# A change to a kernel

A Trainium2 kernel in Tile for eight cores. Each change is traced through the code before it is run; then its result is given, and at the end why.

## The inputs

From the reference program:

~~~python
kernel_name = 'mk_prb_d1_jaxref_r8_9a3f7e'
_drawn_inputs = setup_float32
def setup_float32(seed: int=0):
    np.random.seed(seed)
    _w = jnp.asarray
    def _L0_attn_setup():
        import jax, jax.numpy as jnp
        import numpy as np
        B, S, E, H = (4, 256, 128, 16)
        D = E // H
        def _split_heads(x):
            b, s, _ = x.shape
            return x.reshape(b, s, H, D).transpose(0, 2, 1, 3)
        key = jax.random.key(0)
        ks = jax.random.split(key, 6)
        scale = 1.0 / np.sqrt(E)
        return {'inputs': jax.random.normal(ks[0], (B, S, E), dtype=jnp.float32), 'Wq': jax.random.normal(ks[1], (E, E), dtype=jnp.float32) * scale, 'bq': jnp.zeros((E,), dtype=jnp.float32), 'Wk': jax.random.normal(ks[2], (E, E), dtype=jnp.float32) * scale, 'bk': jnp.zeros((E,), dtype=jnp.float32), 'Wv': jax.random.normal(ks[3], (E, E), dtype=jnp.float32) * scale, 'bv': jnp.zeros((E,), dtype=jnp.float32), 'Wo': jax.random.normal(ks[4], (E, E), dtype=jnp.float32) * scale, 'bo': jnp.zeros((E,), dtype=jnp.float32)}
    _L0_attn_in = _L0_attn_setup()
    def _L0_ffn_setup():
        import jax, jax.numpy as jnp
        import numpy as np
        TOP_K = 2
        key = jax.random.key(0)
        k0, k1, k2, k3, k4 = jax.random.split(key, 5)
        B, S, D, H, E = (4, 256, 128, 256, 8)
        x = jax.random.normal(k0, (B, S, D), dtype=jnp.float32)
        router_w = jax.random.normal(k1, (E, D), dtype=jnp.float32) * D ** (-0.5)
        w_gate = jax.random.normal(k2, (E, D, H), dtype=jnp.float32) * D ** (-0.5)
        w_up = jax.random.normal(k3, (E, D, H), dtype=jnp.float32) * D ** (-0.5)
        w_down = jax.random.normal(k4, (E, H, D), dtype=jnp.float32) * H ** (-0.5)
        return {'x': x, 'router_w': router_w, 'w_gate': w_gate, 'w_up': w_up, 'w_down': w_down}
    _L0_ffn_in = _L0_ffn_setup()
    _d = {'L0_attn_inputs': _L0_attn_in['inputs'], 'L0_attn_Wq': _L0_attn_in['Wq'], 'L0_attn_bq': _L0_attn_in['bq'], 'L0_attn_Wk': _L0_attn_in['Wk'], 'L0_attn_bk': _L0_attn_in['bk'], 'L0_attn_Wv': _L0_attn_in['Wv'], 'L0_attn_bv': _L0_attn_in['bv'], 'L0_attn_Wo': _L0_attn_in['Wo'], 'L0_attn_bo': _L0_attn_in['bo'], 'L0_ffn_router_w': _L0_ffn_in['router_w'], 'L0_ffn_w_gate': _L0_ffn_in['w_gate'], 'L0_ffn_w_up': _L0_ffn_in['w_up'], 'L0_ffn_w_down': _L0_ffn_in['w_down']}
    _x0 = _d['L0_attn_inputs']
    _d['L0_attn_inputs'] = jax.random.normal(jax.random.fold_in(jax.random.key(0), 1), (4, 1024, 128), dtype=_x0.dtype)
    del _x0
    return _d
def setup_float32(seed=0):
    import zlib
    import numpy as np
    out = dict(_drawn_inputs(seed))
    spreads = {'L0_attn_bq': (0.0, 0.8),
     'L0_attn_bk': (0.0, 0.8),
     'L0_attn_bv': (0.0, 0.1),
     'L0_attn_bo': (0.0, 0.1)}
    factors = {}
    for name, (base, spread) in spreads.items():
        noise = np.random.default_rng([zlib.crc32(name.encode()), seed]).standard_normal(out[name].shape)
        drawn = base * np.exp(spread * noise) if base else spread * noise
        out[name] = jnp.asarray(drawn.astype(out[name].dtype))
    for name, factor in factors.items():
        out[name] = (out[name] * factor).astype(out[name].dtype)
    return out
def setup_inputs():
    return {k: jnp.asarray(v).astype(jnp.bfloat16) for k, v in setup_float32(0).items()}
~~~

## The kernel

This version passes the check below.

~~~python
import concourse.bass as bass
from concourse import mybir
from concourse.libnrt import (
    PhysicalAddress,
    get_dma_mask_from_physical,
    logical_to_physical_core_id,
)
F32 = mybir.dt.float32
BF16 = mybir.dt.bfloat16
I32 = mybir.dt.int32
ALU = mybir.AluOpType
ACT = mybir.ActivationFunctionType
AX = mybir.AxisListType
SAFE_SCORE = 70.0
def input_shard_spec():
    return {"L0_attn_inputs": (("core_a", "core_b"), None, None)}
def _constants(nc, cp):
    ident = cp.tile([128, 128], BF16, name="ident")
    nc.gpsimd.memset(ident[:], 1.0)
    nc.gpsimd.affine_select(
        out=ident[:], in_=ident[:], compare_op=ALU.is_equal, fill=0.0,
        base=0, pattern=[[-1, 128]], channel_multiplier=1,
    )
    scr = cp.tile([128, 2], F32, name="scr")
    nc.gpsimd.memset(scr[:], 1e-5)
    vext = cp.tile([128, 8, 16, 9], BF16, name="vext")
    nc.gpsimd.memset(vext[:], 1.0)
    recv = cp.tile([128, 8, 512], BF16, name="recv")
    nc.gpsimd.memset(recv[:], 0.0)
    return ident, scr, vext, recv
def kernel(tc, ins, outs):
    nc = tc.nc
    out = outs[0]
    x_in = ins["L0_attn_inputs"]
    Wq, Wk, Wv, Wo = (ins["L0_attn_" + n] for n in ("Wq", "Wk", "Wv", "Wo"))
    bq, bk, bv, bo = (ins["L0_attn_" + n] for n in ("bq", "bk", "bv", "bo"))
    rw, wg, wu, wd = (ins["L0_ffn_" + n] for n in ("router_w", "w_gate", "w_up", "w_down"))
    PE, DVE, POOL, SP, ACTE = (
        mybir.EngineType.PE,
        mybir.EngineType.DVE,
        mybir.EngineType.Pool,
        mybir.EngineType.SP,
        mybir.EngineType.Activation,
    )
    INV = 1.0 / (8.0**0.5)
    with (
        tc.sbuf_pool(name="const", bufs=1) as cp,
        tc.sbuf_pool(name="pp", bufs=6) as ppool,
        tc.sbuf_pool(name="hp", bufs=3) as hpool,
        tc.psum_pool(name="ps", bufs=3) as ps,
        tc.psum_pool(name="pw", bufs=1) as pw,
        tc.psum_pool(name="po", bufs=1) as po,
        tc.manual_schedule(),
        tc.collective(
            replica_groups=[list(range(8))], shared_outs=[(consts := _constants(nc, cp))[3][:]], sems=3
        ) as cc,
    ):
        ident, scr, vext, recv = consts
        x_sb = cp.tile([128, 2, 4, 128], BF16, name="x_sb")
        nc.sync.dma_start(out=x_sb[:], in_=x_in[0].rearrange("(h p j) d -> p h j d", h=2, p=128, j=4))
        wqk = cp.tile([128, 2, 128], BF16, name="wqk")
        wg_sb = cp.tile([128, 8, 256], BF16, name="wg_sb")
        nc.sync.dma_start(out=wg_sb[:, 0:2], in_=wg[0:2].rearrange("e d h -> d e h"))
        nc.sync.dma_start(out=wqk[:, 1], in_=Wk[:, :])
        nc.sync.dma_start(out=wqk[:, 0], in_=Wq[:, :])
        bqk = cp.tile([128, 2], BF16, name="bqk")
        nc.scalar.dma_start(out=bqk[:, 0:1], in_=bq[:].unsqueeze(1))
        nc.scalar.dma_start(out=bqk[:, 1:2], in_=bk[:].unsqueeze(1))
        nc.sync.dma_start(out=wg_sb[:, 2:8], in_=wg[2:8].rearrange("e d h -> d e h"))
        wvo = cp.tile([128, 2, 128], BF16, name="wvo")
        nc.sync.dma_start(out=wvo[:, 0], in_=Wv[:, :])
        bvo_bc = cp.tile([128, 2, 128], BF16, name="bvo_bc")
        nc.sync.dma_start(out=bvo_bc[:, 0], in_=bv[:].unsqueeze(0).to_broadcast([128, 128]))
        rw_sb = cp.tile([8, 128], BF16, name="rw_sb")
        nc.sync.dma_start(out=rw_sb[:], in_=rw[:, :])
        wu_sb = cp.tile([128, 8, 256], BF16, name="wu_sb")
        nc.sync.dma_start(out=wu_sb[:], in_=wu[:].rearrange("e d h -> d e h"))
        nc.sync.dma_start(out=bvo_bc[:, 1], in_=bo[:].unsqueeze(0).to_broadcast([128, 128]))
        wd_sb = cp.tile([128, 8, 2, 128], BF16, name="wd_sb")
        nc.sync.dma_start(out=wd_sb[:], in_=wd[:].rearrange("e (c p) d -> p e c d", p=128))
        nc.sync.dma_start(out=wvo[:, 1], in_=Wo[:, :])
        ones = cp.tile([128, 512], BF16, name="ones")
        nc.vector.memset(ones[:], 1.0)
        half = nc.partition_id(engines=[DVE]) % 2
        bcol = cp.tile([128, 2], F32, name="bcol")
        nc.gpsimd.tensor_copy(out=bcol[:], in_=bqk[:])
        nc.scalar.activation(scr[:, 0:1], scr[:, 1:2], ACT.Sqrt)
        idv = ident[:].rearrange("p (g s d) -> p s g d", g=4, s=4)
        km = cp.tile([128, 4], F32, name="km")
        nc.vector.tensor_reduce(out=km[:], in_=idv, axis=AX.XY, op=ALU.add)
        kone = cp.tile([128, 5], F32, name="kone")
        nc.vector.tensor_reduce(out=kone[:, 0:4], in_=idv[:, :, :, 0], axis=AX.X, op=ALU.add)
        nc.vector.tensor_copy(out=kone[:, 4:5], in_=kone[:, 0:1])
        qm = cp.tile([128, 4], F32, name="qm")
        nc.vector.tensor_scalar(
            out=qm[:], in0=kone[:, 1:5], scalar1=-1.0, scalar2=1.0, op0=ALU.mult, op1=ALU.add
        )
        blk = cp.tile([128, 16], F32, name="blk")
        nc.vector.tensor_reduce(
            out=blk[:], in_=ident[:].rearrange("p (h d) -> p h d", d=8), axis=AX.X, op=ALU.add
        )
        warm = ps.tile([128, 2, 512], F32, name="warm", tag="s")
        for i in range(16):
            nc.tensor.matmul(warm[:, i % 2], lhsT=ones[:, 0:128], rhs=ones[:], start=True, stop=True)
        xs = cp.tile([128, 2, 4, 128], BF16, name="xs")
        stats = cp.tile([128, 8, 6], F32, name="stats")
        mv = cp.tile([128, 8, 2], F32, name="mv")
        rstd = cp.tile([128, 8], F32, name="rstd")
        xn = cp.tile([128, 2, 4, 128], BF16, name="xn")
        xnT = cp.tile([128, 2, 512], BF16, name="xnT")
        std = cp.tile([128, 8], F32, name="std")
        def ln_stats(h):
            nc.vector.tensor_copy(out=xs[:, h], in_=x_sb[:, bass.ds(1 - half if h else half, 1)].squeeze(1))
            for j in range(4):
                nc.vector.bn_stats(out=stats[:, 4 * h + j], in_=xs[:, h, j])
            for j in range(4):
                nc.vector.bn_aggr(out=mv[:, 4 * h + j], in_=stats[:, 4 * h + j])
            nc.scalar.activation(
                std[:, 4 * h : 4 * h + 4], mv[:, 4 * h : 4 * h + 4, 1], ACT.Sqrt, bias=scr[:, 1:2]
            )
        def ln_apply(h):
            nc.vector.reciprocal(rstd[:, 4 * h : 4 * h + 4], std[:, 4 * h : 4 * h + 4])
            for j in range(4):
                i = 4 * h + j
                nc.vector.tensor_scalar(
                    out=xn[:, h, j], in0=xs[:, h, j], scalar1=mv[:, i, 0:1], scalar2=rstd[:, i : i + 1],
                    op0=ALU.subtract, op1=ALU.mult,
                )
        ln_stats(0)
        ln_stats(1)
        nc.scalar.activation(scr[:, 0:1], scr[:, 1:2], ACT.Silu)
        ln_apply(0)
        xnTm = xnT[:, 0]
        qc = cp.tile([128, 512], BF16, name="qc")
        kc = cp.tile([128, 2, 512], BF16, name="kc")
        qT = cp.tile([128, 4, 512], BF16, name="qT")
        kT = cp.tile([128, 4, 2, 512], BF16, name="kT")
        sg = cp.tile([128, 16, 512], BF16, name="sg")
        def xtrans(h, pool, tag):
            tp = pool.tile([128, 4, 128], BF16, name="tp", tag=tag)
            for j in range(4):
                nc.tensor.transpose(tp[:, j], xn[:, h, j], ident[:])
            return tp
        def kproj(h, pool, tag):
            w = pool.tile([128, 512], F32, name="w", tag=tag)
            nc.tensor.matmul(w[:], lhsT=wqk[:, 1], rhs=xnT[:, h], start=True, stop=True)
            return w
        def gate_silu(c0):
            gp = ps.tile([128, 2, 512], F32, name="gp", tag="s")
            for c in (c0, c0 + 1):
                nc.tensor.matmul(
                    gp[:, c - c0], lhsT=wg_sb[:, c // 2, (c % 2) * 128 : (c % 2 + 1) * 128], rhs=xnTm,
                    start=True, stop=True,
                )
            nc.scalar.activation(sg[:, c0 : c0 + 2], gp[:], ACT.Silu)
        def kset(eng, s, h):
            eng.tensor_scalar(
                out=kT[:, s, h], in0=kc[:, h], scalar1=km[:, s : s + 1], scalar2=kone[:, s + 1 : s + 2],
                op0=ALU.mult, op1=ALU.add,
            )
        def qset(eng, s):
            eng.tensor_scalar(
                out=qT[:, s], in0=qc[:], scalar1=qm[:, s : s + 1], scalar2=0.0, op0=ALU.mult, op1=ALU.add
            )
        xmT = cp.tile([128, 4, 128], BF16, name="xmT")
        rwT = cp.tile([128, 8], BF16, name="rwT")
        def xtr():
            tr = pw.tile([128, 5, 128], BF16, name="tr", tag="w")
            for j in range(4):
                nc.tensor.transpose(tr[:, j], xs[:, 0, j], ident[:])
            nc.tensor.transpose(tr[:, 4, 0:8], rw_sb[:], ident[0:8, 0:8])
            nc.vector.tensor_copy(out=xmT[:], in_=tr[:, 0:4])
            nc.vector.tensor_copy(out=rwT[:], in_=tr[:, 4, 0:8])
        lgc = cp.tile([128, 5, 8], F32, name="lgc")
        lg = cp.tile([128, 4, 8], F32, name="lg")
        mw = cp.tile([128, 4, 8], F32, name="mw")
        mx8 = cp.tile([128, 4, 8], F32, name="mx8")
        rep = cp.tile([128, 4, 8], F32, name="rep")
        sel = cp.tile([128, 4, 8], F32, name="sel")
        th = cp.tile([128, 4, 8], F32, name="th")
        gs = cp.tile([128, 4], F32, name="gs")
        gate = cp.tile([128, 4, 8], BF16, name="gate")
        def logits():
            w = po.tile([128, 5, 8], F32, name="w", tag="o")
            for j in range(4):
                nc.tensor.matmul(w[:, j], lhsT=xmT[:, j], rhs=rwT[:], start=True, stop=True)
            nc.tensor.matmul(w[:, 4], lhsT=ones[:, 0:128], rhs=rwT[:], start=True, stop=True)
            nc.vector.tensor_copy(out=lgc[:], in_=w[:])
            nc.vector.tensor_tensor(
                out=mw[:], in0=mv[:, 0:4, 0].unsqueeze(2).to_broadcast([128, 4, 8]),
                in1=lgc[:, 4].unsqueeze(1).to_broadcast([128, 4, 8]), op=ALU.mult,
            )
            nc.vector.tensor_tensor(out=lg[:], in0=lgc[:, 0:4], in1=mw[:], op=ALU.subtract)
            nc.vector.tensor_tensor(
                out=lg[:], in0=lg[:], in1=rstd[:, 0:4].unsqueeze(2).to_broadcast([128, 4, 8]), op=ALU.mult
            )
        def gates():
            nc.vector.tensor_scalar(out=th[:], in0=th[:], scalar1=1.0, scalar2=0.5, op0=ALU.add, op1=ALU.mult)
            nc.vector.tensor_tensor(out=th[:], in0=th[:], in1=sel[:], op=ALU.mult)
            nc.vector.reduce_sum(out=gs[:], in_=th[:], axis=AX.X)
            nc.vector.tensor_scalar_add(gs[:], gs[:], 1e-10)
            nc.vector.reciprocal(gs[:], gs[:])
            nc.vector.tensor_tensor(
                out=gate[:], in0=th[:], in1=gs[:].unsqueeze(2).to_broadcast([128, 4, 8]), op=ALU.mult
            )
        tp = xtrans(0, pw, "w")
        nc.vector.tensor_copy(out=xnT[:, 0], in_=tp[:].rearrange("p j t -> p (j t)"))
        ln_apply(1)
        gate_silu(0)
        ko = kproj(0, po, "o")
        gate_silu(2)
        cq = pw.tile([128, 512], F32, name="cq", tag="w")
        nc.tensor.matmul(cq[:], lhsT=wqk[:, 0], rhs=xnTm, start=True, stop=True)
        gate_silu(4)
        nc.vector.tensor_scalar(out=kc[:, 0], in0=ko[:], scalar1=bcol[:, 1:2], scalar2=None, op0=ALU.add)
        nc.vector.tensor_scalar(out=qc[:], in0=cq[:], scalar1=bcol[:, 0:1], scalar2=None, op0=ALU.add)
        tp = xtrans(1, po, "o")
        nc.vector.tensor_copy(out=xnT[:, 1], in_=tp[:].rearrange("p j t -> p (j t)"))
        gate_silu(6)
        xtr()
        ko = kproj(1, pw, "w")
        gate_silu(8)
        logits()
        gate_silu(10)
        nc.scalar.activation(th[:], lg[:], ACT.Tanh, scale=0.5)
        nc.vector.tensor_scalar(out=kc[:, 1], in0=ko[:], scalar1=bcol[:, 1:2], scalar2=None, op0=ALU.add)
        for c0 in (12, 14):
            gate_silu(c0)
        nc.scalar.activation(scr[:, 0:1], scr[:, 1:2], ACT.Exp)
        am = cp.tile([128, 2], F32, name="am")
        for j in range(4):
            nc.vector.max(out=mx8[:, j], in_=lg[:, j])
        nc.vector.tensor_reduce(out=am[:, 0:1], in_=qc[:], axis=AX.X, op=ALU.max, apply_absolute_value=True)
        nc.vector.memset(mx8[:, :, 2:8], 3.0e38)
        nc.vector.tensor_reduce(
            out=am[:, 1:2], in_=kc[:].rearrange("p a b -> p (a b)"), axis=AX.X, op=ALU.max,
            apply_absolute_value=True,
        )
        for j in range(2):
            nc.vector.match_replace(out=rep[:, j], in_to_replace=mx8[:, j], in_values=lg[:, j], imm_value=-3.0e38)
        pr = cp.tile([128, 1], F32, name="pr")
        nc.vector.tensor_tensor(out=pr[:], in0=am[:, 0:1], in1=am[:, 1:2], op=ALU.mult)
        for j in range(2, 4):
            nc.vector.match_replace(out=rep[:, j], in_to_replace=mx8[:, j], in_values=lg[:, j], imm_value=-3.0e38)
        bd_ps = po.tile([1, 16], F32, name="bd_ps", tag="o")
        nc.tensor.matmul(bd_ps[:], lhsT=pr[:], rhs=blk[:], start=True, stop=True)
        bmax = cp.tile([1, 1], F32, name="bmax")
        nc.vector.reduce_max(out=bmax[:], in_=bd_ps[:], axis=AX.X)
        nc.vector.tensor_tensor(out=sel[:], in0=rep[:], in1=lg[:], op=ALU.not_equal)
        okf = cp.tile([1, 1], I32, name="okf")
        nc.vector.tensor_scalar(out=okf[:], in0=bmax[:], scalar1=SAFE_SCORE / INV, scalar2=None, op0=ALU.is_le)
        kset(nc.gpsimd, 0, 0)
        qset(nc.gpsimd, 0)
        kset(nc.gpsimd, 0, 1)
        for s in (1, 2, 3):
            for h in range(2):
                kset(nc.gpsimd, s, h)
            qset(nc.gpsimd, s)
        def vproj(h):
            w = (po if h else pw).tile([128, 512], F32, name="w", tag="o" if h else "w")
            for j in range(4):
                nc.tensor.matmul(
                    w[:, j * 128 : (j + 1) * 128], lhsT=xnT[:, h, j * 128 : (j + 1) * 128], rhs=wvo[:, 0],
                    start=True, stop=True,
                )
            nc.vector.tensor_tensor(
                out=vext[:, 4 * h : 4 * h + 4, :, 0:8],
                in0=w[:].rearrange("p (b h d) -> p b h d", h=16, d=8),
                in1=bvo_bc[:, 0].rearrange("p (h d) -> p h d", d=8).unsqueeze(1).to_broadcast([128, 4, 16, 8]),
                op=ALU.add,
            )
        gT = cp.tile([8, 512], BF16, name="gT")
        gD = nc.dram_tensor("gD", [8, 512], BF16)
        gB = cp.tile([128, 8, 512], BF16, name="gB")
        xge = cp.tile([128, 8, 512], BF16, name="xge")
        xbo = cp.tile([128, 4, 128], F32, name="xbo")
        def gate_bc():
            w = pw.tile([8, 512], F32, name="w", tag="w")
            for j in range(4):
                nc.tensor.matmul(
                    w[:, j * 128 : (j + 1) * 128], lhsT=gate[:, j], rhs=ident[:], start=True, stop=True
                )
            nc.vector.tensor_copy(out=gT[:], in_=w[:])
            nc.sync.dma_start(out=gD[:], in_=gT[:])
            for e in range(0, 8, 4):
                nc.sync.dma_start(
                    out=gB[:, e : e + 4], in_=gD[e : e + 4].unsqueeze(0).to_broadcast([128, 4, 512])
                )
            nc.gpsimd.tensor_tensor(
                out=xbo[:], in0=xs[:, 0], in1=bvo_bc[:, 1].unsqueeze(1).to_broadcast([128, 4, 128]), op=ALU.add
            )
        def scale_x(e):
            nc.vector.tensor_tensor(out=xge[:, e], in0=gB[:, e], in1=xnTm, op=ALU.mult)
        hT = cp.tile([128, 16, 512], BF16, name="hT")
        def up(c):
            w = pw.tile([128, 512], F32, name="w", tag="w")
            nc.tensor.matmul(
                w[:], lhsT=wu_sb[:, c // 2, (c % 2) * 128 : (c % 2 + 1) * 128], rhs=xge[:, c // 2],
                start=True, stop=True,
            )
            nc.vector.tensor_tensor(out=hT[:, c], in0=sg[:, c], in1=w[:], op=ALU.mult)
        res = cp.tile([128, 4, 128], F32, name="res")
        accs = {}
        def down(hf, c):
            if c == 0:
                accs[hf] = pw.tile([128, 2, 128], F32, name="acc", tag="w")
            for j in range(2):
                q0 = (2 * hf + j) * 128
                nc.tensor.matmul(
                    accs[hf][:, j], lhsT=hT[:, c, q0 : q0 + 128], rhs=wd_sb[:, c // 2, c % 2],
                    start=(c == 0 and j == 0), stop=(c == 15 and j == 1), skip_group_check=True,
                )
            if c == 15:
                nc.vector.tensor_tensor(
                    out=res[:, 2 * hf : 2 * hf + 2], in0=accs[hf][:], in1=xbo[:, 2 * hf : 2 * hf + 2], op=ALU.add
                )
        ok = nc.values_load(okf[0:1, 0:1], engines=[PE, DVE], min_val=0, max_val=1)
        with tc.If(ok == 0, preferred_fallthrough_block=False):
            for j in range(4):
                nm = hpool.tile([128, 4, 4, 32], BF16, name="nm")
                nc.vector.memset(nm[:], 0.0)
                for h in range(16):
                    g, s = divmod(h, 4)
                    r = 8 * ((s + 1) % 4)
                    m2 = hpool.tile([128, 2], F32, name="m2")
                    for kk in range(2):
                        sc = pw.tile([128, 512], F32, name="sc", tag="w")
                        nc.tensor.matmul(
                            sc[:],
                            lhsT=qT[32 * g : 32 * g + 32, s, j * 128 : (j + 1) * 128],
                            rhs=kT[32 * g : 32 * g + 32, s, kk],
                            start=True, stop=True,
                        )
                        nc.vector.tensor_reduce(out=m2[:, kk : kk + 1], in_=sc[:], axis=AX.X, op=ALU.max)
                    nc.vector.tensor_reduce(
                        out=nm[:, s, g, r : r + 1], in_=m2[:], axis=AX.X, op=ALU.max, negate=True,
                    )
                nt = pw.tile([128, 4, 128], BF16, name="nt", tag="w")
                for s in range(4):
                    nc.tensor.transpose(nt[:, s], nm[:, s].rearrange("p g c -> p (g c)"), ident[:])
                nc.vector.tensor_tensor(
                    out=qT[:, :, j * 128 : (j + 1) * 128], in0=qT[:, :, j * 128 : (j + 1) * 128],
                    in1=nt[:], op=ALU.add,
                )
        pieces = [(0, 256), (256, 128), (384, 128)]
        quads = [(p, s, i) for p, (_, n) in enumerate(pieces) for s in range(4) for i in range(n // 64)]
        NQ = len(quads)
        last = {p: max(k for k, t in enumerate(quads) if t[0] == p) for p in range(3)}
        o_ps = {}
        outb = cp.tile([128, 4, 128], BF16, name="outb")
        at = cp.tile([128, 4, 16, 8], BF16, name="at")
        atT = cp.tile([128, 4, 128], BF16, name="atT")
        def scores(k):
            p, s, i = quads[k]
            q0, n = pieces[p]
            st = [ps.tile([128, 2, 512], F32, name="st", tag="s") for _ in range(2)]
            m = 512 // n
            for b in range(m):
                kb = m * i + b
                for g in range(4):
                    nc.tensor.matmul(
                        st[g // 2][:, g % 2, b * n : (b + 1) * n],
                        lhsT=kT[32 * g : 32 * g + 32, s, kb // 4, (kb % 4) * 128 : (kb % 4 + 1) * 128],
                        rhs=qT[32 * g : 32 * g + 32, s, q0 : q0 + n],
                        start=True, stop=True,
                    )
            return st
        def pvmul(k, pts):
            p, s, i = quads[k]
            _, n = pieces[p]
            m = 512 // n
            for g in range(4):
                h = 4 * g + s
                fresh = p not in o_ps
                if fresh:
                    o_ps[p] = po.tile([128, n // 128, 16, 9], F32, name="o_ps", tag="o")
                for b in range(m):
                    for j in range(n // 128):
                        nc.tensor.matmul(
                            o_ps[p][:, j, h],
                            lhsT=pts[g // 2][:, g % 2, b * n + j * 128 : b * n + (j + 1) * 128],
                            rhs=vext[:, m * i + b, h],
                            start=fresh, stop=(k == last[p] and g == 3 and b == m - 1 and j == n // 128 - 1),
                            skip_group_check=True,
                        )
                        fresh = False
            if i == n // 64 - 1:
                nj, j0 = n // 128, pieces[p][0] // 128
                o = o_ps[p][:].rearrange("p j (g s) d -> p j g s d", s=4)[:, :, :, s]
                a = at[:, j0 : j0 + nj].rearrange("p j (g s) d -> p j g s d", s=4)[:, :, :, s]
                rl = hpool.tile([128, nj, 4, 1], F32, name="rl")
                nc.vector.reciprocal(rl[:], o[:, :, :, 8:9])
                nc.vector.tensor_tensor(
                    out=a, in0=o[:, :, :, 0:8], in1=rl[:].to_broadcast([128, nj, 4, 8]), op=ALU.mult
                )
        def attr(p):
            j0, nj = pieces[p][0] // 128, pieces[p][1] // 128
            atp = pw.tile([128, nj, 128], BF16, name="atp", tag="w")
            for j in range(nj):
                nc.tensor.transpose(atp[:, j], at[:, j0 + j].rearrange("p h d -> p (h d)"), ident[:])
            nc.vector.tensor_copy(out=atT[:, j0 : j0 + nj], in_=atp[:])
        def finish(p):
            j0, nj = pieces[p][0] // 128, pieces[p][1] // 128
            w = pw.tile([128, nj, 128], F32, name="w", tag="w")
            for j in range(nj):
                nc.tensor.matmul(w[:, j], lhsT=atT[:, j0 + j], rhs=wvo[:, 1], start=True, stop=True)
            nc.vector.tensor_tensor(
                out=outb[:, j0 : j0 + nj], in0=w[:], in1=res[:, j0 : j0 + nj], op=ALU.add,
            )
        ov = out[:].rearrange("b (h p j) d -> p (b h) (j d)", h=2, p=128, j=4)
        def gather(p):
            q0, n = pieces[p]
            mine = outb[:].rearrange("p j d -> p (j d)")[:, q0 : q0 + n]
            nc.sync.dma_start(out=ov[:, 0, q0 : q0 + n], in_=mine)
            for arm in tc.SwitchCoreId([POOL], n=128):
                base = arm.logical - arm.logical % 8
                phys = [logical_to_physical_core_id(base + k, arm.node_id_4) % 128 for k in range(8)]
                masks = [get_dma_mask_from_physical(phys[k], phys[0]) for k in range(8)]
                r = arm.logical % 8
                if r == 0:
                    if p == 0:
                        cc.wait_entry_barrier(synchronizes=[recv[:]])
                    cc.wait_inc(
                        cc.sems[p], sum(m.bit_count() for m in masks[1:]), acquire=[recv[:, :, q0 : q0 + n]]
                    )
                else:
                    to = PhysicalAddress.from_phys(phys[0], node_id=arm.node_id_4)
                    cc.remote_dma(
                        recv[:, r, q0 : q0 + n], mine,
                        remote_sem=cc.sems[p], pid=to.pnc, routing_id=to.rid, dma_engine_mask=masks[r],
                    )
            nc.sync.dma_start(out=ov[:, 1:8, q0 : q0 + n], in_=recv[:, 1:8, q0 : q0 + n])
        late = {
            0: [(vproj, 0), (vproj, 1), (gates,), (gate_bc,)],
            3: [(scale_x, e) for e in range(4)],
            4: [(scale_x, e) for e in range(4, 8)],
        }
        ups = [(up, c) for c in range(16)]
        side = []
        for hf in range(2):
            side += [(down, hf, c) for c in range(16)]
            if hf == 0:
                side += ["half", (attr, 0), (finish, 0), "send"]
        cost = {down: 220, attr: 250, finish: 250}
        UP0 = 5
        def run(items, budget):
            while items and budget > 0:
                it = items.pop(0)
                if it == "half":
                    if k <= last[0] + 1:
                        items.insert(0, it)
                        return
                elif it == "send":
                    gather(0)
                else:
                    it[0](*it[1:])
                    budget -= cost.get(it[0], 0)
        nxt = scores(0)
        prev = None
        for k in range(NQ):
            sts, pts = nxt, []
            for st in sts:
                pt = ppool.tile([128, 2, 512], BF16, name="pt")
                nc.scalar.activation(pt[:], st[:], ACT.Exp, scale=INV)
                pts.append(pt)
            if prev is not None:
                pvmul(*prev)
                if prev[0] == last[1]:
                    run(side, 1e9)
                    attr(1)
                    finish(1)
                    gather(1)
            prev = (k, pts)
            if not ups:
                run(side, 200)
            elif k >= UP0 and k % 2:
                f, c = ups.pop(0)
                f(c)
            if k + 1 < NQ:
                nxt = scores(k + 1)
            for f, *a in late.get(k, []):
                f(*a)
            if k >= UP0:
                if ups:
                    f, c = ups.pop(0)
                    f(c)
                else:
                    run(side, 400)
        run(side, 1e9)
        pvmul(*prev)
        attr(2)
        finish(2)
        gather(2)
~~~

## The check

Each version is built for the chip and then run in the instruction-level simulator with its race detector on. The run must end, and the outputs must be finite and agree with the reference within bounds. A version can fail by a data race, a semaphore race, a deadlock, NaN or inf, wrong values, a read of memory that it has not written, or a refusal by the build. The simulator fills memory that was never written with NaN and refuses most reads of bytes that still belong to an earlier tile. Tile gives a tile its slot at its first write; tiles of one tag take their slots in the order in which the code first writes them, while other ready work may be reordered; a deadlock over slots is found when the kernel is built. The race detector takes semaphore waits and drains, with what follows from them, as order. Queue order serves between TensorE's matmuls and transposes, except in the row-tile case below; on another engine it does not order a compute instruction's write after an earlier compute instruction's read, whatever the distance. It also counts as data races, when nothing orders them, two engines on one PSUM bank and 32-partition quadrant, reads included; two matmuls from different row tiles of one tiling mode into one bank and quadrant; and two Pool instructions in which different Q7 cores both read or both write the same 16 partitions, the cores being counted from each operand's start partition. A wait on an engine's compute instruction covers its earlier compute instructions. Most reads of SBUF or PSUM bytes last written under another tensor's name are refused, padding included.

## Change 1, to the kernel above

~~~diff
--- before.py
+++ after.py
@@ -100,37 +100,32 @@
             out=blk[:], in_=ident[:].rearrange("p (h d) -> p h d", d=8), axis=AX.X, op=ALU.add
         )
         warm = ps.tile([128, 2, 512], F32, name="warm", tag="s")
-        for i in range(16):
+        for i in range(10):
             nc.tensor.matmul(warm[:, i % 2], lhsT=ones[:, 0:128], rhs=ones[:], start=True, stop=True)
         xs = cp.tile([128, 2, 4, 128], BF16, name="xs")
-        stats = cp.tile([128, 8, 6], F32, name="stats")
-        mv = cp.tile([128, 8, 2], F32, name="mv")
-        rstd = cp.tile([128, 8], F32, name="rstd")
+        stats = cp.tile([128, 2, 4, 6], F32, name="stats")
+        mv = cp.tile([128, 2, 4, 2], F32, name="mv")
+        rstd = cp.tile([128, 2, 4], F32, name="rstd")
+        std = cp.tile([128, 4], F32, name="std")
+        vare = cp.tile([128, 4], F32, name="vare")
+        mhalf = cp.tile([128, 4], F32, name="mhalf")
+        nc.vector.memset(mhalf[:], -0.5)
         xn = cp.tile([128, 2, 4, 128], BF16, name="xn")
         xnT = cp.tile([128, 2, 512], BF16, name="xnT")
-        std = cp.tile([128, 8], F32, name="std")
-        def ln_stats(h):
-            nc.vector.tensor_copy(out=xs[:, h], in_=x_sb[:, bass.ds(1 - half if h else half, 1)].squeeze(1))
-            for j in range(4):
-                nc.vector.bn_stats(out=stats[:, 4 * h + j], in_=xs[:, h, j])
-            for j in range(4):
-                nc.vector.bn_aggr(out=mv[:, 4 * h + j], in_=stats[:, 4 * h + j])
-            nc.scalar.activation(
-                std[:, 4 * h : 4 * h + 4], mv[:, 4 * h : 4 * h + 4, 1], ACT.Sqrt, bias=scr[:, 1:2]
-            )
-        def ln_apply(h):
-            nc.vector.reciprocal(rstd[:, 4 * h : 4 * h + 4], std[:, 4 * h : 4 * h + 4])
-            for j in range(4):
-                i = 4 * h + j
-                nc.vector.tensor_scalar(
-                    out=xn[:, h, j], in0=xs[:, h, j], scalar1=mv[:, i, 0:1], scalar2=rstd[:, i : i + 1],
-                    op0=ALU.subtract, op1=ALU.mult,
-                )
-        ln_stats(0)
-        ln_stats(1)
-        nc.scalar.activation(scr[:, 0:1], scr[:, 1:2], ACT.Silu)
-        ln_apply(0)
         xnTm = xnT[:, 0]
+        def own(h):
+            return x_sb[:, bass.ds(1 - half if h else half, 1)].squeeze(1)
+        def ln_apply(h, j):
+            nc.vector.tensor_scalar(
+                out=xn[:, h, j], in0=xs[:, h, j], scalar1=mv[:, h, j, 0:1], scalar2=rstd[:, h, j : j + 1],
+                op0=ALU.subtract, op1=ALU.mult,
+            )
+        def bn_stats(h, src):
+            for j in range(4):
+                nc.vector.bn_stats(out=stats[:, h, j], in_=src[:, j])
+        def bn_aggr(h):
+            for j in range(4):
+                nc.vector.bn_aggr(out=mv[:, h, j], in_=stats[:, h, j])
         qc = cp.tile([128, 512], BF16, name="qc")
         kc = cp.tile([128, 2, 512], BF16, name="kc")
         qT = cp.tile([128, 4, 512], BF16, name="qT")
@@ -141,9 +136,9 @@
             for j in range(4):
                 nc.tensor.transpose(tp[:, j], xn[:, h, j], ident[:])
             return tp
-        def kproj(h, pool, tag):
+        def proj(i, h, pool, tag):
             w = pool.tile([128, 512], F32, name="w", tag=tag)
-            nc.tensor.matmul(w[:], lhsT=wqk[:, 1], rhs=xnT[:, h], start=True, stop=True)
+            nc.tensor.matmul(w[:], lhsT=wqk[:, i], rhs=xnT[:, h], start=True, stop=True)
             return w
         def gate_silu(c0):
             gp = ps.tile([128, 2, 512], F32, name="gp", tag="s")
@@ -153,24 +148,21 @@
                     start=True, stop=True,
                 )
             nc.scalar.activation(sg[:, c0 : c0 + 2], gp[:], ACT.Silu)
-        def kset(eng, s, h):
-            eng.tensor_scalar(
+        def kset(s, h):
+            nc.gpsimd.tensor_scalar(
                 out=kT[:, s, h], in0=kc[:, h], scalar1=km[:, s : s + 1], scalar2=kone[:, s + 1 : s + 2],
                 op0=ALU.mult, op1=ALU.add,
             )
-        def qset(eng, s):
-            eng.tensor_scalar(
+        def qset(s):
+            nc.gpsimd.tensor_scalar(
                 out=qT[:, s], in0=qc[:], scalar1=qm[:, s : s + 1], scalar2=0.0, op0=ALU.mult, op1=ALU.add
             )
+        def bias(dst, w, i):
+            nc.vector.tensor_scalar(out=dst, in0=w[:], scalar1=bcol[:, i : i + 1], scalar2=None, op0=ALU.add)
+        def flat(t):
+            return t[:].rearrange("p j t -> p (j t)")
         xmT = cp.tile([128, 4, 128], BF16, name="xmT")
         rwT = cp.tile([128, 8], BF16, name="rwT")
-        def xtr():
-            tr = pw.tile([128, 5, 128], BF16, name="tr", tag="w")
-            for j in range(4):
-                nc.tensor.transpose(tr[:, j], xs[:, 0, j], ident[:])
-            nc.tensor.transpose(tr[:, 4, 0:8], rw_sb[:], ident[0:8, 0:8])
-            nc.vector.tensor_copy(out=xmT[:], in_=tr[:, 0:4])
-            nc.vector.tensor_copy(out=rwT[:], in_=tr[:, 4, 0:8])
         lgc = cp.tile([128, 5, 8], F32, name="lgc")
         lg = cp.tile([128, 4, 8], F32, name="lg")
         mw = cp.tile([128, 4, 8], F32, name="mw")
@@ -180,82 +172,85 @@
         th = cp.tile([128, 4, 8], F32, name="th")
         gs = cp.tile([128, 4], F32, name="gs")
         gate = cp.tile([128, 4, 8], BF16, name="gate")
-        def logits():
-            w = po.tile([128, 5, 8], F32, name="w", tag="o")
-            for j in range(4):
-                nc.tensor.matmul(w[:, j], lhsT=xmT[:, j], rhs=rwT[:], start=True, stop=True)
-            nc.tensor.matmul(w[:, 4], lhsT=ones[:, 0:128], rhs=rwT[:], start=True, stop=True)
-            nc.vector.tensor_copy(out=lgc[:], in_=w[:])
-            nc.vector.tensor_tensor(
-                out=mw[:], in0=mv[:, 0:4, 0].unsqueeze(2).to_broadcast([128, 4, 8]),
-                in1=lgc[:, 4].unsqueeze(1).to_broadcast([128, 4, 8]), op=ALU.mult,
-            )
-            nc.vector.tensor_tensor(out=lg[:], in0=lgc[:, 0:4], in1=mw[:], op=ALU.subtract)
-            nc.vector.tensor_tensor(
-                out=lg[:], in0=lg[:], in1=rstd[:, 0:4].unsqueeze(2).to_broadcast([128, 4, 8]), op=ALU.mult
-            )
-        def gates():
-            nc.vector.tensor_scalar(out=th[:], in0=th[:], scalar1=1.0, scalar2=0.5, op0=ALU.add, op1=ALU.mult)
-            nc.vector.tensor_tensor(out=th[:], in0=th[:], in1=sel[:], op=ALU.mult)
-            nc.vector.reduce_sum(out=gs[:], in_=th[:], axis=AX.X)
-            nc.vector.tensor_scalar_add(gs[:], gs[:], 1e-10)
-            nc.vector.reciprocal(gs[:], gs[:])
-            nc.vector.tensor_tensor(
-                out=gate[:], in0=th[:], in1=gs[:].unsqueeze(2).to_broadcast([128, 4, 8]), op=ALU.mult
-            )
+        am = cp.tile([128, 3], F32, name="am")
+        pr = cp.tile([128, 1], F32, name="pr")
+        bmax = cp.tile([1, 1], F32, name="bmax")
+        okf = cp.tile([1, 1], I32, name="okf")
+        def amax(i, src):
+            nc.vector.tensor_reduce(
+                out=am[:, i : i + 1], in_=src, axis=AX.X, op=ALU.max, apply_absolute_value=True
+            )
+        def match(j):
+            nc.vector.match_replace(out=rep[:, j], in_to_replace=mx8[:, j], in_values=lg[:, j], imm_value=-3.0e38)
+        bn_stats(0, own(0))
+        bn_aggr(0)
+        nc.scalar.activation(std[:], mv[:, 0, :, 1], ACT.Sqrt, bias=scr[:, 1:2])
+        nc.scalar.activation(scr[:, 0:1], scr[:, 1:2], ACT.Silu)
+        nc.vector.tensor_copy(out=xs[:, 0], in_=own(0))
+        nc.vector.tensor_copy(out=xs[:, 1], in_=own(1))
+        nc.vector.reciprocal(rstd[:, 0], std[:])
+        for j in range(4):
+            ln_apply(0, j)
         tp = xtrans(0, pw, "w")
-        nc.vector.tensor_copy(out=xnT[:, 0], in_=tp[:].rearrange("p j t -> p (j t)"))
-        ln_apply(1)
+        nc.vector.tensor_copy(out=xnTm, in_=flat(tp))
         gate_silu(0)
-        ko = kproj(0, po, "o")
+        ko = proj(1, 0, po, "o")
+        bn_stats(1, xs[:, 1])
+        bn_aggr(1)
+        nc.vector.tensor_scalar_add(vare[:], mv[:, 1, :, 1], 1e-5)
+        nc.gpsimd.tensor_tensor(out=rstd[:, 1], in0=vare[:], in1=mhalf[:], op=ALU.pow)
+        bias(kc[:, 0], ko, 1)
         gate_silu(2)
-        cq = pw.tile([128, 512], F32, name="cq", tag="w")
-        nc.tensor.matmul(cq[:], lhsT=wqk[:, 0], rhs=xnTm, start=True, stop=True)
+        cq = proj(0, 0, pw, "w")
+        bias(qc[:], cq, 0)
         gate_silu(4)
-        nc.vector.tensor_scalar(out=kc[:, 0], in0=ko[:], scalar1=bcol[:, 1:2], scalar2=None, op0=ALU.add)
-        nc.vector.tensor_scalar(out=qc[:], in0=cq[:], scalar1=bcol[:, 0:1], scalar2=None, op0=ALU.add)
+        gate_silu(6)
+        for j in range(4):
+            ln_apply(1, j)
+        tr = pw.tile([128, 5, 128], BF16, name="tr", tag="w")
+        for j in range(4):
+            nc.tensor.transpose(tr[:, j], xs[:, 0, j], ident[:])
+        nc.tensor.transpose(tr[:, 4, 0:8], rw_sb[:], ident[0:8, 0:8])
+        nc.vector.tensor_copy(out=xmT[:], in_=tr[:, 0:4])
+        nc.vector.tensor_copy(out=rwT[:], in_=tr[:, 4, 0:8])
+        gate_silu(8)
         tp = xtrans(1, po, "o")
-        nc.vector.tensor_copy(out=xnT[:, 1], in_=tp[:].rearrange("p j t -> p (j t)"))
-        gate_silu(6)
-        xtr()
-        ko = kproj(1, pw, "w")
-        gate_silu(8)
-        logits()
+        nc.vector.tensor_copy(out=xnT[:, 1], in_=flat(tp))
         gate_silu(10)
+        ko = proj(1, 1, pw, "w")
+        w = po.tile([128, 5, 8], F32, name="w", tag="o")
+        for j in range(4):
+            nc.tensor.matmul(w[:, j], lhsT=xmT[:, j], rhs=rwT[:], start=True, stop=True)
+        nc.tensor.matmul(w[:, 4], lhsT=ones[:, 0:128], rhs=rwT[:], start=True, stop=True)
+        amax(0, qc[:])
+        bias(kc[:, 1], ko, 1)
+        nc.vector.tensor_copy(out=lgc[:], in_=w[:])
+        nc.vector.tensor_tensor(
+            out=mw[:], in0=mv[:, 0, :, 0].unsqueeze(2).to_broadcast([128, 4, 8]),
+            in1=lgc[:, 4].unsqueeze(1).to_broadcast([128, 4, 8]), op=ALU.mult,
+        )
+        amax(1, kc[:, 0])
+        nc.vector.tensor_tensor(out=lg[:], in0=lgc[:, 0:4], in1=mw[:], op=ALU.subtract)
+        amax(2, kc[:, 1])
+        nc.vector.tensor_tensor(
+            out=lg[:], in0=lg[:], in1=rstd[:, 0].unsqueeze(2).to_broadcast([128, 4, 8]), op=ALU.mult
+        )
+        nc.vector.scalar_tensor_tensor(
+            out=pr[:], in0=am[:, 1:2], scalar=am[:, 2:3], in1=am[:, 0:1], op0=ALU.max, op1=ALU.mult
+        )
+        gate_silu(12)
         nc.scalar.activation(th[:], lg[:], ACT.Tanh, scale=0.5)
-        nc.vector.tensor_scalar(out=kc[:, 1], in0=ko[:], scalar1=bcol[:, 1:2], scalar2=None, op0=ALU.add)
-        for c0 in (12, 14):
-            gate_silu(c0)
+        gate_silu(14)
         nc.scalar.activation(scr[:, 0:1], scr[:, 1:2], ACT.Exp)
-        am = cp.tile([128, 2], F32, name="am")
+        for s, h in ((0, 0), (0, -1), (1, 0), (1, -1), (0, 1), (1, 1), (2, 0), (2, 1), (2, -1), (3, 0), (3, 1), (3, -1)):
+            qset(s) if h < 0 else kset(s, h)
+        bd_ps = po.tile([1, 16], F32, name="bd_ps", tag="o")
+        nc.tensor.matmul(bd_ps[:], lhsT=pr[:], rhs=blk[:], start=True, stop=True)
         for j in range(4):
             nc.vector.max(out=mx8[:, j], in_=lg[:, j])
-        nc.vector.tensor_reduce(out=am[:, 0:1], in_=qc[:], axis=AX.X, op=ALU.max, apply_absolute_value=True)
+        nc.vector.reduce_max(out=bmax[:], in_=bd_ps[:], axis=AX.X)
         nc.vector.memset(mx8[:, :, 2:8], 3.0e38)
-        nc.vector.tensor_reduce(
-            out=am[:, 1:2], in_=kc[:].rearrange("p a b -> p (a b)"), axis=AX.X, op=ALU.max,
-            apply_absolute_value=True,
-        )
-        for j in range(2):
-            nc.vector.match_replace(out=rep[:, j], in_to_replace=mx8[:, j], in_values=lg[:, j], imm_value=-3.0e38)
-        pr = cp.tile([128, 1], F32, name="pr")
-        nc.vector.tensor_tensor(out=pr[:], in0=am[:, 0:1], in1=am[:, 1:2], op=ALU.mult)
-        for j in range(2, 4):
-            nc.vector.match_replace(out=rep[:, j], in_to_replace=mx8[:, j], in_values=lg[:, j], imm_value=-3.0e38)
-        bd_ps = po.tile([1, 16], F32, name="bd_ps", tag="o")
-        nc.tensor.matmul(bd_ps[:], lhsT=pr[:], rhs=blk[:], start=True, stop=True)
-        bmax = cp.tile([1, 1], F32, name="bmax")
-        nc.vector.reduce_max(out=bmax[:], in_=bd_ps[:], axis=AX.X)
-        nc.vector.tensor_tensor(out=sel[:], in0=rep[:], in1=lg[:], op=ALU.not_equal)
-        okf = cp.tile([1, 1], I32, name="okf")
         nc.vector.tensor_scalar(out=okf[:], in0=bmax[:], scalar1=SAFE_SCORE / INV, scalar2=None, op0=ALU.is_le)
-        kset(nc.gpsimd, 0, 0)
-        qset(nc.gpsimd, 0)
-        kset(nc.gpsimd, 0, 1)
-        for s in (1, 2, 3):
-            for h in range(2):
-                kset(nc.gpsimd, s, h)
-            qset(nc.gpsimd, s)
         def vproj(h):
             w = (po if h else pw).tile([128, 512], F32, name="w", tag="o" if h else "w")
             for j in range(4):
@@ -263,6 +258,8 @@
                     w[:, j * 128 : (j + 1) * 128], lhsT=xnT[:, h, j * 128 : (j + 1) * 128], rhs=wvo[:, 0],
                     start=True, stop=True,
                 )
+            return w
+        def vbias(h, w):
             nc.vector.tensor_tensor(
                 out=vext[:, 4 * h : 4 * h + 4, :, 0:8],
                 in0=w[:].rearrange("p (b h d) -> p b h d", h=16, d=8),
@@ -295,10 +292,12 @@
         def up(c):
             w = pw.tile([128, 512], F32, name="w", tag="w")
             nc.tensor.matmul(
-                w[:], lhsT=wu_sb[:, c // 2, (c % 2) * 128 : (c % 2 + 1) * 128], rhs=xge[:, c // 2],
-                start=True, stop=True,
+                w[:], lhsT=wu_sb[:, c // 2, (c % 2) * 128 : (c % 2 + 1) * 128],
+                rhs=xnTm if c < NPLAIN else xge[:, c // 2], start=True, stop=True,
             )
             nc.vector.tensor_tensor(out=hT[:, c], in0=sg[:, c], in1=w[:], op=ALU.mult)
+        def scale_h(c):
+            nc.gpsimd.tensor_tensor(out=hT[:, c], in0=hT[:, c], in1=gB[:, c // 2], op=ALU.mult)
         res = cp.tile([128, 4, 128], F32, name="res")
         accs = {}
         def down(hf, c):
@@ -314,6 +313,8 @@
                 nc.vector.tensor_tensor(
                     out=res[:, 2 * hf : 2 * hf + 2], in0=accs[hf][:], in1=xbo[:, 2 * hf : 2 * hf + 2], op=ALU.add
                 )
+        NPLAIN = 4
+        vw = [vproj(0), vproj(1)]
         ok = nc.values_load(okf[0:1, 0:1], engines=[PE, DVE], min_val=0, max_val=1)
         with tc.If(ok == 0, preferred_fallthrough_block=False):
             for j in range(4):
@@ -430,19 +431,34 @@
                         remote_sem=cc.sems[p], pid=to.pnc, routing_id=to.rid, dma_engine_mask=masks[r],
                     )
             nc.sync.dma_start(out=ov[:, 1:8, q0 : q0 + n], in_=recv[:, 1:8, q0 : q0 + n])
+        def gates():
+            for j in range(4):
+                match(j)
+            nc.vector.tensor_scalar(out=th[:], in0=th[:], scalar1=1.0, scalar2=0.5, op0=ALU.add, op1=ALU.mult)
+            vbias(0, vw[0])
+            nc.vector.tensor_tensor(out=sel[:], in0=rep[:], in1=lg[:], op=ALU.not_equal)
+            vbias(1, vw[1])
+            nc.vector.tensor_tensor(out=th[:], in0=th[:], in1=sel[:], op=ALU.mult)
+            nc.vector.reduce_sum(out=gs[:], in_=th[:], axis=AX.X)
+            nc.vector.tensor_scalar_add(gs[:], gs[:], 1e-10)
+            nc.vector.reciprocal(gs[:], gs[:])
+            nc.vector.tensor_tensor(
+                out=gate[:], in0=th[:], in1=gs[:].unsqueeze(2).to_broadcast([128, 4, 8]), op=ALU.mult
+            )
         late = {
-            0: [(vproj, 0), (vproj, 1), (gates,), (gate_bc,)],
-            3: [(scale_x, e) for e in range(4)],
-            4: [(scale_x, e) for e in range(4, 8)],
+            0: [(gate_bc,), (up, 0)],
+            1: [(up, 1)],
+            2: [(up, 2)],
+            3: [(up, 3)] + [(scale_x, e) for e in range(2, 4)],
+            4: [(scale_h, c) for c in range(4)] + [(scale_x, e) for e in range(4, 8)],
         }
-        ups = [(up, c) for c in range(16)]
+        ups = [(up, c) for c in range(NPLAIN, 16)]
         side = []
         for hf in range(2):
             side += [(down, hf, c) for c in range(16)]
             if hf == 0:
                 side += ["half", (attr, 0), (finish, 0), "send"]
         cost = {down: 220, attr: 250, finish: 250}
-        UP0 = 5
         def run(items, budget):
             while items and budget > 0:
                 it = items.pop(0)
@@ -455,6 +471,8 @@
                 else:
                     it[0](*it[1:])
                     budget -= cost.get(it[0], 0)
+        todo = [1, 2]
+        gates()
         nxt = scores(0)
         prev = None
         for k in range(NQ):
@@ -465,29 +483,27 @@
                 pts.append(pt)
             if prev is not None:
                 pvmul(*prev)
-                if prev[0] == last[1]:
-                    run(side, 1e9)
-                    attr(1)
-                    finish(1)
-                    gather(1)
             prev = (k, pts)
             if not ups:
                 run(side, 200)
-            elif k >= UP0 and k % 2:
-                f, c = ups.pop(0)
-                f(c)
             if k + 1 < NQ:
                 nxt = scores(k + 1)
             for f, *a in late.get(k, []):
                 f(*a)
-            if k >= UP0:
+            if k >= NPLAIN:
                 if ups:
                     f, c = ups.pop(0)
                     f(c)
                 else:
                     run(side, 400)
+            if k > last[1] and not side and 1 in todo:
+                todo.remove(1)
+                attr(1)
+                finish(1)
+                gather(1)
         run(side, 1e9)
         pvmul(*prev)
-        attr(2)
-        finish(2)
-        gather(2)
+        for p in todo:
+            attr(p)
+            finish(p)
+            gather(p)
~~~

### Trace

1. The hunks in order.
   - Warm-up drops from 16 to 10 matmuls into `warm` (ps, tag "s").
   - `stats`, `mv`, `rstd` become [128,2,4,...]. `std` shrinks to [128,4]. `vare` and `mhalf` are new.
   - `ln_stats` and the old `ln_apply` are split into `own`, `bn_stats`, `bn_aggr` and a per-j `ln_apply`.
   - `kproj` becomes `proj(i, h, ...)`. `kset` and `qset` fix the engine to Pool. `bias` and `flat` are new.
   - `xtr`, `logits` and the old `gates` go inline or move; `am` grows to three columns. The "w" and "o" tiles and the Pool `kset`/`qset` calls are reordered.
   - `vproj` now returns its PSUM tile, and a new `vbias` reads it.
   - `up` takes `xnTm` for c < 4; `scale_h` is new. `vw = [vproj(0), vproj(1)]` stands before the `tc.If`.
   - `gates()` is defined and called after the `tc.If`, and holds `vbias(0, vw[0])` and `vbias(1, vw[1])`.
   - `late`, `ups`, the quad loop and the tail are rearranged, with `todo = [1, 2]`.

2. Warm-up: `for i in range(10)` with `i % 2` still writes both banks of `warm`, and nobody reads it. Ten even trips give five writes per bank, so this closes.

3. Layer norm, half 0. `bn_stats(0, own(0))` reads `x_sb` through the dynamic slice and fills `stats[:, 0, 0..3]`; `bn_aggr(0)` fills `mv[:, 0]`; Sqrt reads `mv[:, 0, :, 1]` with bias `scr[:, 1:2]`, memset to 1e-5. The reciprocal writes `rstd[:, 0]` before `ln_apply(0, j)` reads it, and `xs[:, 0]` is copied just before. Every byte has a writer.

4. Half 1. Is `rstd[:, 1]` formed before `ln_apply(1, j)`? `tensor_scalar_add(vare[:], mv[:, 1, :, 1], 1e-5)` and then a Pool `pow` with `mhalf` at -0.5 give (var + 1e-5)^-0.5. All operands are [128,4] F32 in SBUF, so the rule that GpSimd cannot touch PSUM is respected. The Trainium skill does not list `pow` for this engine; a refusal there is a small residual risk. The value matches the reciprocal of the square root.

5. Tag "w" (pool `pw`, bufs=1) up to the If. The first-write order is `tp` of half 0, `cq`, `tr`, `ko` of half 1, `vw[0]`. Their readers are the copy to `xnTm`, `bias(qc[:], cq, 0)`, the copies to `xmT` and `rwT`, and `bias(kc[:, 1], ko, 1)`. Each reader is written ahead of the next tile's first write, so `vw[0]` obtains the slot.

6. Tag "o" (pool `po`, bufs=1). The order is `ko` of half 0, `tp` of half 1, the logits `w`, `bd_ps`, `vw[1]`. The readers `bias(kc[:, 0], ko, 1)`, the copy to `xnT[:, 1]`, the copy to `lgc` and `reduce_max` on `bd_ps` each precede the next write. The later `o_ps` of piece 0 is first written by `pvmul(0)` at k=1, after `vbias(1, vw[1])` in `gates()`. Tag "o" closes.

7. The reader of `vw[0]` is not where it was. The old `vproj(h)` held matmul and add together, at k=0, after the If. Now the matmuls come before `ok = nc.values_load(...)`, and the only reader, `vbias(0, vw[0])`, is in `gates()`, called after the If just before `nxt = scores(0)`. Does anything between them want the same slot?

8. Inside `with tc.If(ok == 0, ...)` the first trip, j=0, h=0, kk=0, does `sc = pw.tile([128, 512], F32, name="sc", tag="w")` and a matmul into `sc`. Later in the same trip come `nt = pw.tile(..., tag="w")` and four transposes. Pool `pw` has `bufs=1` and this is the tag of `vw[0]`. Per j there are 32 `sc` tiles and one `nt`, so the block asks for the one slot 132 times.

9. Who frees it? `vw[0]` is released only when its last accessor is done, which is the add into `vext[:, 0:4, :, 0:8]` in `vbias(0, vw[0])`. That instruction is written after the If, while `sc` needs the slot within it. The cycle is: first write of `sc` waits for release of `vw[0]`; release waits for `vbias(0)`; `vbias(0)` follows the block that holds `sc`.

10. Could `vbias(0)` be pulled in front of the If? Its inputs (`vw[0]`, `bvo_bc`, `vext`) depend on nothing in the block, so by data alone it could. The kernel runs under `tc.manual_schedule()`, though, and an If is scheduled as one unit that outside work does not interleave. The written order therefore leaves the add behind the block. Whether the builder would hoist it is not shown by any printed line.

11. Does it matter that the branch may not be taken with this data? Slots are assigned when the kernel is built, for the If body too. A false `ok == 0` does not remove the request for the slot.

12. Could another bank serve? Pool `ps` holds three tiles of 2×512 F32, 4 KiB or two banks each, so six banks; `pw` and `po` take one each. That is all eight banks, and tag "w" has one slot only. No spare exists.

13. The remaining places. `up(0..3)` with `xnTm` and `scale_h(0..3)` at k=4: the up result times the gate of expert `c // 2` is linear, so scaling afterwards agrees. The first `down` comes once `ups` is empty: 12 entries, one per k from 4 to 15, so at k=16, well after `scale_h`. `scale_x` for e=2,3 at k=3 and e=4..7 at k=4 precedes `up(4)`, the first reader of `xge[:, 2]`. These close.

14. Tail. `pieces` give 16, 8 and 8 quads, so `last` is 15, 23, 31. `half` requires k > 16, after `pvmul(15)` at k=16. Piece 1 starts at `k > last[1]`, from k=24 on, by which time `pvmul(23)` has been issued, and only with `side` empty, so `acc` does not hold "w" while `attr(1)` wants it. `todo` then holds 2, or 1 and 2. `gather(0)` stays first because `send` is in `side`, so the entry barrier still precedes the other pieces.

15. Safety bound: `pr` is max(am1, am2) times am0, the same product as before. `bd_ps`, `bmax` and `okf` keep their order. `vext` is filled by both `vbias` calls before `pvmul(0)`. `gates` reads `th`, `rep`, `lg` and `mx8`, each written earlier; `match(j)` for all four j runs before `sel`. No stale read appears.

16. Weighing: the operand, value and order questions close, with `pow` on Pool a minor risk. The slot cycle of steps 7 to 12 is met first, at build, and stands unless `vbias(0)` is hoisted over the If, which the manual schedule argues against. The forecast is a deadlock over the single "w" slot: `vw[0]` is held across an If whose `sc` needs it.

Verdict before the run: it deadlocks (chance of passing: 12 in 100).

### Result

The version deadlocked.

~~~text
concourse.bass_interp.DeadlockException: Deadlock detected!
Tile sc_367 (needed by I-363, BassTileConditionalBlock from kernel.py::319) is waiting for a slot of tag 'w' of pool 'pw' (bufs=1); all of that tag's slots are held by w_342.
If the tiles on a line above must be live at the same time, raise bufs= for their tag or give some of them another tag.
Core 0, ins I-911, InstMatchReplace from kernel.py::184 deadlocked waiting for instruction I-363, BassTileConditionalBlock from kernel.py::319 to start in instruction I-911
Core 0, ins I-912, InstMatchReplace from kernel.py::184 deadlocked waiting for instruction I-911, InstMatchReplace from kernel.py::184 to start in instruction I-912
Core 0, ins I-913, InstMatchReplace from kernel.py::184 deadlocked waiting for instruction I-912, InstMatchReplace from kernel.py::184 to start in instruction I-913
Core 0, ins I-915, InstTensorScalarPtr from kernel.py::437 deadlocked waiting for instruction I-914, InstMatchReplace from kernel.py::184 to start in instruction I-915
Core 0, ins I-916, InstTensorTensor from kernel.py::263 deadlocked waiting for instruction I-915, InstTensorScalarPtr from kernel.py::437 to start in instruction I-916
Core 0, ins I-917, InstTensorTensor from kernel.py::439 deadlocked waiting for instruction I-912, InstMatchReplace from kernel.py::184 to complete in instruction I-917
Core 0, ins I-917, InstTensorTensor from kernel.py::439 deadlocked waiting for instruction I-914, InstMatchReplace from kernel.py::184 to complete in instruction I-917
Core 0, ins I-917, InstTensorTensor from kernels/tile_own_c7f6c91
~~~

## Trying a fix

Steps 7 to 10 found it: `sc_367`, needed by block I-363, waits for tag 'w' of pool 'pw', held by `w_342`, which is `vw[0]`; its reader `vbias(0, vw[0])` is written behind the block. That add must precede the `tc.If`; `vw[1]` uses tag "o", unrequested there.

~~~diff
--- before.py
+++ after.py
@@ -316,4 +316,5 @@
         NPLAIN = 4
         vw = [vproj(0), vproj(1)]
+        vbias(0, vw[0])
         ok = nc.values_load(okf[0:1, 0:1], engines=[PE, DVE], min_val=0, max_val=1)
         with tc.If(ok == 0, preferred_fallthrough_block=False):
@@ -436,5 +437,4 @@
                 match(j)
             nc.vector.tensor_scalar(out=th[:], in0=th[:], scalar1=1.0, scalar2=0.5, op0=ALU.add, op1=ALU.mult)
-            vbias(0, vw[0])
             nc.vector.tensor_tensor(out=sel[:], in0=rep[:], in1=lg[:], op=ALU.not_equal)
             vbias(1, vw[1])
~~~

The add is now written before the block, needs nothing from it, and releases `vw[0]` before `sc` asks for the slot. No tile is added, and `vext` is still filled before `pvmul(0)`. `vw[1]` stays in the "o" slot until `gates()`, ahead of the first `o_ps`. The deadlock could have hidden a fault at run time, such as the Pool `pow` or the later rounding through `scale_h`; both look sound, so a pass is likely. Chance of passing: 88 in 100.

The patched version passed the check.

The run confirms that the early add ends the deadlock, and nothing else failed; the patched version was not run on a chip. The patch cures the fault. It gives up the place of the first `vbias` among the match results in `gates()`. "That add must precede the `tc.If`" is too strong: `sc` and `nt` could be given slots of tag "s" instead. No run tested the other hunks alone.

## Why change 1 failed

The rule is that the block is scheduled as one unit and its slots are requested at build, whether or not the branch would be taken. So, under the manual schedule, where a tile holds the only slot of a tag, is last accessed behind the block and another tile inside the block needs that slot, cures are to write the holder's last access before the block, to write the holder wholly behind it, to give one of the two another tag, or to raise the tag's `bufs`. It rests on `bufs=1`, `tc.manual_schedule()`, the message and the check's text. Before the change, `vproj` held matmul and add together and ran at k=0, behind the block.

On a chip. The build stops while the instructions are being ordered, so no program exists and nothing reaches a chip.

The trace in hindsight. Steps 7 to 9 decided it, and the count of 132 requests in step 8 holds: 4 × (32 + 1).

Step 12 is false in "No spare exists." All eight banks are reserved, but the three "s" slots are free for the block: the last earlier "s" tile, `gp` of `gate_silu(14)`, has its reader, the Silu, before the If.

Step 10 left open whether the add would be hoisted over the block; the message settles that it was not. Step 11 is confirmed, since the failure came at build. Step 4's doubt about `pow` on Pool is settled for the simulator: the patched version keeps that line and passed.

To carry over. When a change splits a PSUM tile's write from its last read and places them on either side of a `tc.If` under a manual schedule, check that no tile inside the block uses that tile's tag with too few bufs, even if the branch is not expected to run.
